# A change to a kernel

A Trainium2 kernel in raw Bass. Each change is traced through the code before it is run; then its result is given, and at the end why.

## The inputs

From the reference program:

~~~python
kernel_name = 'mk_gps_d1_gnn_r8_c30f04'
~~~

The reference program's inputs, by name, type and shape:

~~~text
x: float32 [1250, 512]
src: int32 [20000]
dst: int32 [20000]
L0_gnn_eps: float32 []
L0_gnn_W1: float32 [512, 1024]
L0_gnn_b1: float32 [1024]
L0_gnn_g1: float32 [1024]
L0_gnn_be1: float32 [1024]
L0_gnn_W2: float32 [1024, 512]
L0_gnn_b2: float32 [512]
L0_gnn_g2: float32 [512]
L0_gnn_be2: float32 [512]
L0_mix_Wq: float32 [512, 512]
L0_mix_bq: float32 [512]
L0_mix_Wk: float32 [512, 512]
L0_mix_bk: float32 [512]
L0_mix_Wv: float32 [512, 512]
L0_mix_bv: float32 [512]
L0_mix_Wp: float32 [512, 512]
L0_mix_bp: float32 [512]
L0_ffn_hash_proj: float32 [4, 512, 64]
L0_ffn_W1: float32 [64, 512, 256]
L0_ffn_W2: float32 [64, 256, 512]
~~~

## The kernel

This version passes the check below. Parts that the changes do not touch are left out, as marked.

~~~python
import concourse.bass as bass
from concourse import mybir
from contextlib import ExitStack
F32 = mybir.dt.float32
I32 = mybir.dt.int32
U32 = mybir.dt.uint32
BF16 = mybir.dt.bfloat16
F16 = mybir.dt.float16
F32R = mybir.dt.float32r
ALU = mybir.AluOpType
ACT = mybir.ActivationFunctionType
AX = mybir.AxisListType
N = 1250
NT = 10
D = 512
HID = 1024
NE = 20000
ET = 157
WIN = 28
WKEY = NT * WIN
ATW = N + WIN
OHG = 4
SPREAD = 15
BATCH = [(0, 1), (1, 3), (3, 6), (6, 10)]
NX, NY = 9, 6
CH = [(0, 418), (418, 416), (834, 416)]
NEXP = 64
CAP = 156
def rows(i):
    return min(128, N - 128 * i)
def edge_groups():
    out, t = [], 0
    while t < ET:
        m = 1
        while m < 4 and t + m < ET:
            a, b = 128 * t, min(128 * (t + m + 1), NE)
            if N * (b * b - a * a) > 20 * NE * NE:
                break
            m += 1
        out.append((t, m))
        t += m
    return out
GRP = edge_groups()
NG = len(GRP)
def front_schedule():
    due = []
    def at(t, *step):
        due.append((t, len(due), step))
# ... lines 49 to 63 left out
    for i in range(NT):
        k = begin + pair * i
        xt = k - (3.0 if i else 1.5)
        at(xt - 1.2, "xn", i)
        at(xt, "xt", i)
# ... lines 69 to 89 left out
    for c in range(3):
        base = first + 10 * turn * c
        for i in range(NT):
# ... lines 93 to 95 left out
            at(base + turn * i, "agg", c, i)
        zb = base + (3.5 if c else 2.5)
        at((first - 7, first - 3.5, first + 9)[c], "z", c)
        at((first - 6, first - 2.5, first + 10)[c], "zr", c)
# ... lines 100 to 125 left out
GROUPS = [(0, 4), (4, 8), (8, NT)]
ARGMAX = [(0, 6), (6, NT)]
STATS = [(0, 6), (6, NT)]
def route_order():
    order = [("lgp", i) for i in range(5)]
    for i in range(6):
        order += [("rt", i), ("lgt", i)] if i < 5 else [("lgp", i), ("lgt", i), ("rt", i)]
        order += [("lgc", i), ("xac", i), ("sta", i)]
    order += [("rv", 0), ("am", 0)]
    for i in (6, 7):
        order += [("rt", i), ("xac", i)]
    for i in range(6, NT):
        order += [("lgp", i), ("lgt", i), ("lgc", i)]
    order += [("rs", 0), ("sta", 6), ("sta", 7), ("am", 1)] + [("nrm", i) for i in range(4)]
    for i in (8, 9):
        order += [("rt", i), ("xac", i)]
    order += [("pick",), ("nrm", 4), ("nrm", 5), ("sta", 8), ("sta", 9), ("rv", 1), ("rs", 1)]
    return order + [("nrm", i) for i in range(6, NT)]
def bank_plan(order):
    filled, plan = [0] * 8, {}
    def fill(key, *banks):
        for b in banks:
            filled[b] += 1
        plan[key] = [(b, filled[b]) for b in banks]
    mix, nb = 0, 0
    for step in order:
        kind = step[0]
# ... lines 153 to 168 left out
        elif kind == "agg" and step[2] == NT - 1:
            fill(("agg", step[1]), *(range(4) if step[1] == 1 else range(4, 8)))
        elif kind == "zb":
            fill(step, *(range(4, 8) if step[1] == 1 else range(4)))
        elif kind in ("flag", "z"):
            fill(step, 6 if kind == "flag" else (4, 5, 0)[step[1]])
        elif kind == "kvt":
            fill(step, 0)
        elif kind in ("m", "p"):
# ... lines 178 to 184 left out
    for t in range(4):
        keys += [("h2", t, c) for c in range(3)]
        keys += [("xat", t - 1, g) for g in range(3)] if t else []
        keys += ["hpm"] if t == 1 else []
    keys += [("xat", 3, g) for g in range(3)]
    keys += [({"lgp": "lg", "rt": "rt"}[step[0]], step[1]) for step in route_order() if step[0] in ("lgp", "rt")]
    for key in keys:
        fill(key, nb % 8)
# ... lines 193 to 195 left out
        nb += 1
    for step in expert_order():
        r = step[1]
        fill(step, {"tr": 0, "up": 2, "down": 4, "hid": 6}[step[0]] + r % 2)
    return plan
def expert_order():
    order = [("tr", 0)]
    for r in range(32):
        order += [("tr", r + 1)] if r + 1 < 32 else []
        order.append(("up", r))
        order += [("down", r - 1)] if r >= 2 else []
        order.append(("hid", r))
        order += [("down", 0)] if r == 0 else []
    return order + [("down", 31)]
def gnn_mix_moe(nc, x_in, edg_in, chk_in, low_in, w1g, w2g, wqkvp, hp_in, vec_in, brow_in, cst_in, we_in, out):
    xn_d = nc.dram_tensor("xn_rows", [N, D], F32, kind="Internal").ap()
    xx_d = nc.dram_tensor("xx_rows", [N, D], F32, kind="Internal").ap()
    y_d = nc.dram_tensor("y_rows", [2 * N, D], F32, kind="Internal").ap()
    with ExitStack() as ctx:
        def sb(name, shape, dt=F32):
            return ctx.enter_context(nc.sbuf_tensor(name, shape, dt))
        def sem(name):
            return ctx.enter_context(nc.semaphore("s_" + name))
        mm, transpose = nc.tensor.matmul, nc.tensor.transpose
        V, A, G = nc.vector, nc.scalar, nc.gpsimd
        SPLIT, END = 20240, 44204
        cuts = [0, 5000, 10000, SPLIT, 27896, 32896, 36992, END]
        with ExitStack() as names:
            ROUND = [names.enter_context(nc.sbuf_tensor(f"ROUND_{q}", [128, cuts[q + 1] - cuts[q]], F32R))
                     for q in range(len(cuts) - 1)]
        BIG1 = sb("BIG1", [128, SPLIT])
        BIG2 = sb("BIG2", [128, END - SPLIT])
        def big(first, size):
            return BIG1[:, first:first + size] if first < SPLIT else BIG2[:, first - SPLIT:first - SPLIT + size]
        def rounded(first, size):
            q = max(k for k in range(len(ROUND)) if cuts[k] <= first)
            return ROUND[q][:, first - cuts[q]:first - cuts[q] + size]
        def by(ap, k):
            return ap.rearrange("p (k n) -> p k n", k=k)
        XA = sb("XA", [128, NT, D])
        CST = sb("CST", [128, 743])
        VEC = sb("VEC", [128, 45])
        XG4 = sb("XG4", [128, D])
        KSUM = sb("KSUM", [128, D])
        KVB = sb("KVB", [128, 4, 128])
        KSB = sb("KSB", [128, 4, 128])
        KS32 = sb("KS32", [128, 4, 32])
        EDG = sb("EDG", [128, 2, ET], I32)
        LOROW = sb("LOROW", [1, NG], I32)
        FLAG = sb("FLAG", [1, 4])
        FLAGI = sb("FLAGI", [1, 4], I32)
        EST = sb("EST", [128, 4])
        DC = sb("DC", [128, 2])
        IC = sb("IC", [128, 2], I32)
        ST = sb("ST", [128, NT, 6])
        MV = sb("MV", [128, NT, 2])
        RR = sb("RR", [128, NT])
        NM = sb("NM", [128, NT])
        RP1 = sb("RP1", [128, NT])
        BST = sb("BST", [128, 2, 3, 6])
        BMV = sb("BMV", [128, 2, 8])
        NBQ = sb("NBQ", [128, 4])
        BQ1 = sb("BQ1", [128, 4])
        OPE = sb("OPE", [128, 1])
        EPS = sb("EPS", [128, 1])
        TRIB = sb("TRIB", [128, 128], BF16)
        ONEB = sb("ONEB", [128, 128], BF16)
        TIDX = sb("TIDX", [128, 32], I32)
        SCIDX = sb("SCIDX", [128, 32], I32)
        PS = ctx.enter_context(nc.psum_tensor("PS", [128, 8, 512], F32))
        IDN = CST[:, 0:128]
        TRI = CST[:, 128:256]
        IOTA = CST[:, 256:544]
        BD = CST[:, 544:672]
        VAL = CST[:, 672:682]
        AID = CST[:, 682:702]
        ONE = CST[:, 742:743]
# ... lines 273 to 276 left out
        XT, HTL, HTH = by(big(XT0, 5000), 4), by(rounded(XT0, 5000), 4), by(rounded(XT0 + 5000, 5000), 4)
        HTHf = HTH.bitcast(F32)
        XN, XNL, XNH = by(big(XN0, 5120), NT), by(rounded(XN0, 5120), NT), by(rounded(XN0 + 5120, 5120), NT)
        XNHf, XNLf = XNH.bitcast(F32), XNL.bitcast(F32)
        AT16 = by(big(AT0, 6390).bitcast(F16), NT)
        ATR = [rounded(AT0 + 6400 + 418 * s, 418) for s in range(3)]
        QT = by(big(QT0, 5000), 4)
        QZL, QZH = by(rounded(QT0, 5000), 4), by(rounded(RW0, 5000), 4)
        QZHf = QZH.bitcast(F32)
        GTS = by(big(KK0, 2048), 4)
        TMP = by(big(TM0, 2048), 4)
        WV = by(big(TM0, 2048), 4)
        WK, WQ = by(big(RW0, 2048), 4), by(big(RW0 + 2048, 2048), 4)
        PHI = [TMP[:, 0, :], TMP[:, 2, :], big(KK0, 512), big(KK0 + 512, 512)]
        BK, BP = big(BR0, 512), KSB[:, :, :].rearrange("p r e -> p (r e)")
        KEYOH = big(XT0 + 5000, OHG * 2 * WKEY).bitcast(F16).rearrange("p (g m w) -> p g m w", g=OHG, m=4)
        SRCOH = big(XT0 + 7240, OHG * 256).bitcast(F16).rearrange("p (g m w) -> p g m w", g=OHG, m=4)
        KEYF, SMF, NSM = (big(XT0 + 8264 + ET * q, ET) for q in range(3))
        IOTA16 = big(XT0 + 8740, 144).bitcast(F16)
        DIF = by(big(XT0 + 8884, 512).bitcast(F16), 8)
        WP = by(big(OH0, 2048), 4)
        CHK = by(big(KK0, 2 * ET).bitcast(I32), 2)
        SELB = big(XT0 + 9868, 128)
        KBI, REL, ORD = (big(XT0 + 9396 + ET * q, ET) for q in range(3))
        FRWi = big(KK0 + 2 * ET, ET)[0:1, :].bitcast(I32)
        ZR = [XG4[:, 0:418], KVB[:, :, :].rearrange("p r e -> p (r e)")[:, 0:418], XG4[:, 0:418]]
        ML, MH = by(rounded(AT0, 2048), 4), by(rounded(AT0 + 2048, 2048), 4)
# ... lines 304 to 314 left out
        HP = by(big(XT0 + 5000, 1024), 4)
        ZERO = KVB[:, :, :].rearrange("p r e -> p (r e)")
        XNF = XN
        GXW = big(TM0, 512)
        OHW = big(TM0 + 512, 256)
        IOTAW = IOTA[:, 0:250]
        TM2 = by(big(40720, 2048), 4)
        RB = big(42768, 1152)
        XX = [TM2[:, 0, :], XG4[:, :], *(a[:, :, :].rearrange("p r e -> p (r e)") for a in (KSB, KVB))]
        RT = big(XT0, 4608)
        LG = big(41232, 2560).rearrange("p (a e) -> p a e", a=4 * NT)
        WIN1, WIN2 = (big(43792 + 160 * q, 160).rearrange("p (i a b) -> p i a b", i=NT, a=4) for q in range(2))
        IOTB, REV = big(44112, 32).bitcast(BF16), big(44144, 32).bitcast(BF16)
        AHL = big(44176, 20).bitcast(BF16)
        AHI, ALO = AHL[:, 0:20], AHL[:, 20:40]
        S1 = big(18312, 1928)
        off = [0]
        def scr(n):
            off[0] += n
            return S1[:, off[0] - n:off[0]]
        IOTAQ = scr(64).bitcast(F16)
        BEFORE = scr(16).rearrange("p (a b) -> p a b", a=4)
        SAME = scr(20)
        MX, IR, RANK = scr(40), scr(40), scr(40)
        PICK = scr(80).rearrange("p (i k h) -> p i k h", i=NT, k=2)
        REST = scr(20)
        SEL = scr(10).bitcast(BF16)
        SELI, ODDI = scr(20).bitcast(I32), scr(20).bitcast(I32)
        ODD, SIGN, BASE, PAIR = scr(20), scr(20), scr(20), scr(20)
        RAW, POSf, QS = scr(20), scr(20), scr(20)
        QP = scr(10).bitcast(F16)
        OHS = scr(320).bitcast(BF16).rearrange("p (i e) -> p i e", i=NT)
        EQB = scr(768).bitcast(BF16).rearrange("p (a e) -> p a e", e=NEXP)
        OHE = RT[:, 0:640].bitcast(BF16).rearrange("p (i k e) -> p i k e", i=NT, k=2)
        PRD = RT[:, 640:1920].rearrange("p (i k e) -> p i k e", i=NT, k=2)
        LQ = RT[:, 1920:3200].bitcast(BF16).rearrange("p (a q) -> p a q", a=20)
        RP, RPH, RPL = (RT[:, 3200 + 320 * q:3520 + 320 * q].bitcast(BF16).rearrange("p (a r) -> p a r", a=20)
                        for q in range(3))
        VIDX = RT[:, 4200:4264].rearrange("p (a r) -> p a r", a=2)
        RT5 = [RT[:, q:q + D] for q in range(0, 4608, D)]
        XG = [TM2[:, 0, :], TM2[:, 1, :], TM2[:, 2, :], XG4[:, :], *RT5[0:NX - 4]]
        HG = S1[:, 900:1412].rearrange("p (s d) -> p s d", s=2)
        HT = TM2[:, 3, :].rearrange("p (s d) -> p s d", s=2)
        XTT = [a[:, :, :].rearrange("p r e -> p (r e)") for a in (KSB, KVB)]
        YS = [RB[:, 0:512], RB[:, 512:1024], *RT5[NX - 4:NX + NY - 6]]
        YL = big(6024, 10240).rearrange("p (i a d) -> p i a d", i=NT, a=2)
        yv = y_d.rearrange("(t a) d -> t a d", a=2)
        ring = [big(q, 2048) for q in [6024, 16264, *range(8072, 14217, 2048), *range(20240, 38673, 2048)]]
        NR = len(ring)
        def slot(e):
            return e if e < NR else slot(2 * ((e - NR) // 2) + (e - NR) % 2)
        order = front_schedule()
        plan = bank_plan(order)
        ro = expert_order()
        def at_of(key):
            return plan[key][0]
        full = [sem(f"full{b}") for b in range(8)]
        moved = [sem(f"moved{b}") for b in range(8)]
        sd_row = [sem(f"d_row{i}") for i in range(NT)]
        sd_edg, sd_cst, sd_vec, sd_brow, sd_w1, sd_hp, sd_w2, sd_yz, sd_out = (
            sem("d_" + n) for n in ("edg", "cst", "vec", "brow", "w1", "hp", "w2", "yz", "out"))
        sd_w = {n: sem("d_w" + n) for n in "kvqp"}
        sd_xxs = [sem(f"d_xxs{q}") for q in range(4)]
        sd_we = [sem(f"d_we{q}") for q in range(NR)]
        sd_xg = [sem(f"d_xg{q}") for q in range(NX)]
        sd_ys = [sem(f"d_ys{q}") for q in range(NY)]
        (s_pool, s_key, s_dif, s_oh, s_soa, s_sod, s_koh, s_st, s_sq, s_rr, s_xn, s_xh, s_xl, s_res0, s_kr, s_ke,
         s_phi, s_ksum, s_g, s_ope, s_qr, s_qe, s_q, s_atr, s_agg, s_hth, s_htl, s_qz, s_qzl,
         s_kvt, s_mh) = (
            sem(n) for n in ("pool", "key", "dif", "oh", "soa", "sod", "koh", "st", "sq", "rr", "xn", "xh", "xl", "res0",
                             "kr", "ke", "phi", "ksum", "g", "ope", "qr", "qe", "q", "atr",
                             "agg", "hth", "htl", "qz", "qzl", "kvt", "mh"))
        (s_link, s_w1h, s_w1s, s_w2s, s_nv, s_ns, s_nb, s_relu, s_h1h, s_h1s, s_rv, s_rs, s_nrm, s_nrm2, s_sel, s_par, s_lgz, s_ohs, s_lq,
         s_tidx, s_res, s_most) = (
            sem(n) for n in ("link", "w1h", "w1s", "w2s", "nv", "ns", "nb", "relu", "h1h", "h1s", "rv", "rs", "nrm", "nrm2", "sel",
                             "par", "lgz", "ohs", "lq", "tidx", "res", "most"))
        fu = {n: sem("fu_" + n) for n in
              ("load", "idx", "w", "row", "xt", "xc", "up", "gelu", "down", "yc", "sc", "xg", "ys", "hid", "dve", "tab", "end")}
        ra = {n: sem("ra_" + n) for n in ("one", "sum", "end", "x", "t", "u", "s")}
        ra.update({n: fu[n] for n in ("idx", "row", "dve")})
        M2 = CAP - 64
        EX = big(20240, 2048)
        L2 = big(22288, 20 * M2).rearrange("p (a q) -> p a q", a=20)
        R2F = big(24336, 20 * NEXP).rearrange("p (a e) -> p a e", a=20)
        V2 = big(26384, NEXP)[0:M2, :]
        V3 = big(26448, NEXP)[0:M2, :]
        T2 = big(26512, NEXP)[0:M2, :].bitcast(I32)
        S2 = big(26576, NEXP)[0:M2, :].bitcast(I32)
        IT, IS = big(26640, 1)[0:M2, :].bitcast(I32), big(26641, 1)[0:M2, :].bitcast(I32)
        DSTC, SRCC = EDG[:, 1, :], EDG[:, 0, :]
        NKEY = {"key": 1, "bad": 2, "flag": 3}
        TILES = [0] + [t + m for t, m in GRP]
        SRC_ON_ACT = [g % 3 != 0 for g in range(NG)]
        def stored(sems, last, n):
            return [(sems[q % n], 16 * (q // n + 1)) for q in range(max(0, last - n + 1), last + 1)]
        def conv_free(j):
            if j % NT == NT - 1:
                b, use = plan["agg", j // NT][3]
                return full[b], use
            return s_agg, (j // NT) * (NT - 1) + j % NT + 1
        def end_of_experts(eng):
            eng.wait_ge(s_res, 1)
            b, use = at_of(("down", 31))
            eng.wait_ge(full[b], use)
            for sm, value in stored(sd_ys, 31, NY):
                eng.wait_ge(sm, value)
        def tensor(pe):
            def products(o, ah, al, bh, bl, first, last):
                mm(o, ah, bh, start=first, stop=False)
                mm(o, ah, bl, start=False, stop=False)
                return mm(o, al, bh, start=False, stop=last)
            def bank(key):
                b, use = at_of(key)
                if use > 1:
                    pe.wait_ge(moved[b], use - 1)
                return b, use
            for step in order:
# ... lines 432 to 475 left out
                elif kind == "atm":
                    g, (b, use) = step[1], bank(("at", step[1]))
                    t0, m = GRP[g]
                    if SRC_ON_ACT[g]:
                        pe.wait_ge(s_soa, sum(SRC_ON_ACT[:g + 1]))
                    else:
                        pe.wait_ge(s_sod, TILES[g + 1] - sum(GRP[q][1] for q in range(g) if SRC_ON_ACT[q]))
                    for q in range(m):
# ... lines 484 to 587 left out
            def rows_of_x(f):
                pe.wait_ge(s_res0, NT)
                for g, (a, e) in enumerate(GROUPS):
                    b, use = bank(("xat", f, g))
                    for i in range(a, e):
                        ins = transpose(PS[:, b, 128 * (i - a):128 * (i - a) + rows(i)], XA[0:rows(i), i, 128 * f:128 * f + 128],
                                        IDN[0:rows(i), 0:rows(i)])
                    ins.then_inc(full[b], 1)
# ... lines 596 to 620 left out
            for step in route_order():
                kind = step[0]
                if kind in ("lgp", "lgt"):
# ... lines 624 to 628 left out
                    b, use = at_of(("lg", i))
                    for t in range(3) if kind == "lgp" else (3,):
                        bx, ux = at_of(("xat", t, g))
                        pe.wait_ge(moved[bx], ux)
                        ins = mm(PS[0:n, b, 0:256], H2[:, t, 128 * i:128 * i + n], HP[:, t, :], start=(t == 0), stop=(t == 3))
                    if kind == "lgt":
                        ins.then_inc(full[b], 1)
                elif kind == "rt":
                    i, n, (b, use) = step[1], rows(step[1]), bank(step)
                    bx, ux = at_of(("xat", 3, i // 4))
# ... lines 639 to 659 left out
                mm(PS[:, b, 0:32], LQ[:, j, :], RPH[:, j, :], start=(j == 0), stop=False)
                ins = mm(PS[:, b, 0:32], LQ[:, j, :], RPL[:, j, :], start=False, stop=(j == 19))
            ins.then_inc(full[b], 1)
            b, use = at_of("most")
            pe.wait_ge(moved[b], use - 1)
            pe.wait_ge(s_most, 1)
            transpose(PS[0:1, b, 0:128], EST[:, 3:4], IDN).then_inc(full[b], 1)
            for step in ro:
                kind, r, (b, use) = step[0], step[1], at_of(step)
                s = r % 2
                pe.wait_ge(moved[b], use - 1)
                if kind == "tr":
                    pe.wait_ge(sd_xg[r % NX], 16 * (r // NX + 1))
                    for k in range(4):
                        ins = transpose(PS[:, b, 128 * k:128 * k + 128], XG[r % NX][:, 128 * k:128 * k + 128], IDN)
                elif kind == "up":
                    bt, ut = at_of(("tr", r))
                    pe.wait_ge(moved[bt], ut)
                    for j in range(2):
                        e = 2 * r + j
                        pe.wait_ge(sd_we[e % NR], 16 * (e // NR + 1))
                    for k in range(4):
                        for j in range(2):
                            buf = ring[slot(2 * r + j)]
                            ins = mm(PS[64 * j:64 * j + 64, b, 0:256], XTT[s][:, 128 * k + 64 * j:128 * k + 64 * j + 64],
                                     buf[:, 256 * k:256 * k + 256], start=(k == 0), stop=(k == 3))
                elif kind == "hid":
                    bu, uu = at_of(("up", r))
                    pe.wait_ge(moved[bu], uu)
                    for f2 in range(2):
                        ins = transpose(PS[:, b, 128 * f2:128 * f2 + 128], HG[:, s, 128 * f2:128 * f2 + 128], IDN)
                else:
                    bh, uh = at_of(("hid", r))
                    pe.wait_ge(moved[bh], uh)
                    for f2 in range(2):
                        for j in range(2):
                            buf = ring[slot(2 * r + j)]
                            ins = mm(PS[64 * j:64 * j + 64, b, :], HT[:, s, 128 * f2 + 64 * j:128 * f2 + 64 * j + 64],
                                     buf[:, 1024 + 512 * f2:1024 + 512 * f2 + 512], start=(f2 == 0), stop=(f2 == 1))
                ins.then_inc(full[b], 1)
            end_of_experts(pe)
            most = pe.value_load(FLAGI[0:1, 1:2], min_val=0, max_val=2 * N)
            with pe.If(most >= 64):
                full_pe(pe)
        def vector(dve):
            done = [0]
            def link(ins):
                done[0] += 1
                ins.then_inc(s_link, 1)
                dve.wait_ge(s_link, done[0])
            KBIi, SMIi = KBI.bitcast(I32), ORD.bitcast(I32)
            dve.wait_ge(sd_cst, 16)
            V.tensor_copy(IOTA16, IOTA).then_inc(s_oh, 1)
            dve.wait_ge(s_pool, 1)
            for step in order:
# ... lines 715 to 741 left out
                elif kind == "st":
                    i, n = step[1], rows(step[1])
                    dve.wait_ge(sd_row[i], 16)
                    link(V.bn_stats(ST[0:n, i, :], XA[0:n, i, :]))
                    V.bn_aggr(MV[0:n, i, :], ST[0:n, i, :]).then_inc(s_st, 1)
                elif kind == "rr":
# ... lines 748 to 789 left out
                elif kind == "ata":
# ... lines 791 to 794 left out
                    if g:
                        bp, up = at_of(("at", g - 1))
                        dve.wait_ge(moved[bp], up)
                    else:
                        dve.wait_ge(s_pool, 2)
                    dve.wait_ge(full[b], use)
# ... lines 801 to 809 left out
                elif kind == "xl":
                    i, n = step[1], rows(step[1])
                    dve.wait_ge(s_xh, i + 1)
                    if i < NT - 1:
                        dve.wait_ge(s_g, i + 1)
                    else:
                        b, use = plan["gts"][3]
                        dve.wait_ge(full[b], use)
# ... lines 818 to 880 left out
                elif kind == "pa":
                    i, n, (b, use) = step[1], rows(step[1]), at_of(("p", step[1]))
                    dve.wait_ge(full[b], use)
                    V.scalar_tensor_tensor(XA[0:n, i, :], XA[0:n, i, :], RP1[0:n, i:i + 1], PS[0:n, b, :], ALU.mult,
                                           ALU.add).then_inc(moved[b], 1)
                elif kind == "w1l":
# ... lines 887 to 889 left out
            def residual(i):
                n, (b, use) = rows(i), at_of(("p", i))
                dve.wait_ge(moved[b], use)
                V.scalar_tensor_tensor(XA[0:n, i, :], XA[0:n, i, :], NM[0:n, i:i + 1], BP[0:n, :], ALU.add,
                                       ALU.add).then_inc(s_res0, 1)
            def norm(t, s, m, key, buf, gam, bet):
# ... lines 896 to 908 left out
            for t in range(8):
# ... lines 910 to 917 left out
                V.tensor_tensor(W2L[:, t, :], W2[:, t, :], W2Hf[:, t, :], ALU.subtract).then_inc(s_w2s, 1)
                for q in ([t - 1] if t else []) + ([7] if t == 7 else []):
                    for c, (o, w) in enumerate(CH):
                        dve.wait_ge(s_h1h, 3 * q + c + 1)
                        ins = V.tensor_tensor(H1L[q][:, o:o + w], H1[q][:, o:o + w], H1Hf[q][:, o:o + w], ALU.subtract)
                    ins.then_inc(s_h1s, 1)
            def add_x(f):
                for g, (a, e) in enumerate(GROUPS):
                    o, w = 128 * a, min(128 * e, N) - 128 * a
                    b, use = at_of(("xat", f, g))
                    dve.wait_ge(full[b], use)
                    dve.wait_ge(s_relu, 9 + f if f < 3 else 12 + g)
                    V.tensor_tensor(H2[:, f, o:o + w], H2[:, f, o:o + w], PS[:, b, 0:w], ALU.add).then_inc(moved[b], 1)
            V.tensor_copy(TRIB[:, :], TRI).then_inc(s_ohs, 1)
# ... lines 932 to 952 left out
            def pick():
# ... lines 954 to 968 left out
                dve.wait_ge(s_sel, 1)
                b, use = at_of(("rt", NT - 1))
                dve.wait_ge(full[b], use)
                link(V.tensor_tensor(OHE, IOTB.unsqueeze(1).unsqueeze(1).broadcast_to([128, NT, 2, NEXP]),
                                     SEL.rearrange("p (i k) -> p i k", i=NT).unsqueeze(3).broadcast_to([128, NT, 2, NEXP]),
                                     ALU.is_equal))
                V.tensor_tensor(OHS, OHE[:, :, 0, :], OHE[:, :, 1, :], ALU.add).then_inc(s_ohs, 1)
# ... lines 976 to 986 left out
            for step in route_order():
                kind = step[0]
                if kind == "am":
# ... lines 990 to 992 left out
                    dve.wait_ge(moved[b], use)
                    wide = [128, 4 * (e - a), NEXP]
                    link(V.tensor_reduce(MX[:, m].unsqueeze(2), LG[:, m, :], AX.X, ALU.max))
                    eq = EQB[:, 0:4 * (e - a), :]
# ... lines 997 to 999 left out
                elif kind == "sta":
                    i, n, (b, use) = step[1], rows(step[1]), at_of(("rt", step[1]))
                    dve.wait_ge(moved[b], use)
                    link(V.bn_stats(ST[0:n, i, :], XA[0:n, i, :]))
                    V.bn_aggr(MV[0:n, i, :], ST[0:n, i, :]).then_inc(s_st, 1)
                elif kind == "rv":
# ... lines 1006 to 1015 left out
            for q, (i, e) in enumerate(((0, 8), (8, NT))):
                b, use = at_of(f"below{q}")
                before = PS[:, b, 0:64 * (e - i)].rearrange("p (i e) -> p i e", e=NEXP).unsqueeze(2).broadcast_to(
                    [128, e - i, 2, NEXP])
                dve.wait_ge(full[b], use)
                V.tensor_tensor(PRD[:, i:e, :, :], OHE[:, i:e, :, :], before, ALU.mult).then_inc(moved[b], 1)
# ... lines 1022 to 1043 left out
            for step in ro:
                kind, r, (b, use) = step[0], step[1], at_of(step)
                if kind == "hid":
                    dve.wait_ge(full[b], use)
                    if r >= 2:
                        bd, ud = at_of(("down", r - 2))
                        dve.wait_ge(full[bd], ud)
                    V.tensor_copy(HT[:, r % 2, :], PS[:, b, 0:256]).then_inc(moved[b], 1)
                elif kind == "down":
                    dve.wait_ge(full[b], use)
                    if r >= NY:
                        dve.wait_ge(sd_ys[r % NY], 16 * (r // NY))
                    V.tensor_copy(YS[r % NY], PS[:, b, :]).then_inc(moved[b], 1)
            end_of_experts(dve)
            most = dve.value_load(FLAGI[0:1, 1:2], min_val=0, max_val=2 * N)
            with dve.If(most >= 64):
                full_dve(dve)
            for i in range(NT):
                n = rows(i)
                dve.wait_ge(sd_row[i], 32)
                link(V.tensor_tensor(YL[0:n, i, 0, :], YL[0:n, i, 0, :], YL[0:n, i, 1, :], ALU.add))
                V.scalar_tensor_tensor(YL[0:n, i, 0, :], YL[0:n, i, 0, :], 0.5, XA[0:n, i, :], ALU.mult,
                                       ALU.add).then_inc(s_res, 1)
        def scalar(act):
            act.dma_start(CST[:, :], cst_in[:, 0:743]).then_inc(sd_cst, 16)
            act.dma_start(WK, wqkvp[0].rearrange("(k p) n -> p k n", p=128)).then_inc(sd_w["k"], 16)
            act.dma_start(VEC[:, :], vec_in[:, :]).then_inc(sd_vec, 16)
            act.dma_start(BK, brow_in[:, 0:512]).then_inc(sd_brow, 16)
            act.dma_start(BP, brow_in[:, 512:1024]).then_inc(sd_brow, 16)
            act.dma_start(SELB, cst_in[:, 743:871]).then_inc(sd_brow, 16)
            act.dma_start(WQ, wqkvp[2].rearrange("(k p) n -> p k n", p=128)).then_inc(sd_w["q"], 16)
            act.dma_start(WP, wqkvp[3].rearrange("(k p) n -> p k n", p=128)).then_inc(sd_w["p"], 16)
            for step in order:
                kind = step[0]
                if kind == "sq":
                    q = slice(*BATCH[step[1]])
                    act.wait_ge(s_st, BATCH[step[1]][1])
                    if step[1] == 0:
                        act.wait_ge(s_pool, 2)
                    A.activation(RR[:, q], MV[:, q, 1], ACT.Sqrt, bias=EPS[:, 0:1]).then_inc(s_sq, 1)
                elif kind == "xn":
                    i, n = step[1], rows(step[1])
                    act.wait_ge(s_rr, 1 + sum(i >= b for _, b in BATCH[:-1]))
                    A.activation(XN[0:n, i, :], XA[0:n, i, :], ACT.Identity, bias=NM[0:n, i:i + 1],
                                 scale=RR[0:n, i:i + 1]).then_inc(s_xn, 1)
                elif kind == "xtc":
# ... lines 1090 to 1131 left out
                elif kind == "qact":
# ... lines 1133 to 1136 left out
                    if m < 2:
                        act.wait_ge(s_phi, NT)
                        act.wait_ge(s_ope, 3)
                    else:
                        act.wait_ge(s_q, m - 1)
                    act.wait_ge(full[b], use)
# ... lines 1143 to 1174 left out
            def norm(t, m, buf):
                act.wait_ge(s_nv, t + 1)
                A.activation(m[:, 3:4], m[:, 2:3], ACT.Sqrt).then_inc(s_ns, 1)
                act.wait_ge(s_nb, t + 1)
                for a, e in GROUPS if t == 11 else [(0, NT)]:
                    part = buf[:, 128 * a:min(128 * e, N)]
                    A.activation(part, part, ACT.Relu, bias=m[:, 7:8], scale=m[:, 5:6]).then_inc(s_relu, 1)
            for t in range(8):
# ... lines 1183 to 1186 left out
                norm(t, BMV[:, t % 2, :], H1[t])
                for q in ([t - 1] if t else []) + ([7] if t == 7 else []):
                    act.wait_ge(s_relu, q + 1)
                    if q >= 5:
# ... lines 1191 to 1200 left out
            for step in route_order():
# ... lines 1202 to 1208 left out
                elif kind == "xac":
                    i, n, (b, use) = step[1], rows(step[1]), at_of(("rt", step[1]))
                    act.wait_ge(full[b], use)
                    A.copy(XA[0:n, i, :], PS[0:n, b, :]).then_inc(moved[b], 1)
                elif kind == "rs":
                    a, e = STATS[step[1]]
                    act.wait_ge(s_rv, step[1] + 1)
                    A.activation(RR[:, a:e], RR[:, a:e], ACT.Sqrt).then_inc(s_rs, 1)
                elif kind == "nrm":
# ... lines 1218 to 1221 left out
                    if i >= 4:
                        act.wait_ge(sd_xxs[i % 4], 16 * (i // 4))
                    A.activation(XX[i % 4][0:n, :], XA[0:n, i, :], ACT.Identity, bias=NM[0:n, i:i + 1],
                                 scale=RR[0:n, i:i + 1]).then_inc(s_nrm2, 1)
                    act.wait_ge(s_nrm2, i + 1)
                    act.dma_start(xx_d[128 * i:128 * i + n, :], XX[i % 4][0:n, :]).then_inc(sd_xxs[i % 4], 16)
            for step in ro:
                kind, r, (b, use) = step[0], step[1], at_of(step)
                s = r % 2
                if kind == "tr":
                    act.wait_ge(full[b], use)
                    if r >= 2:
                        bu, uu = at_of(("up", r - 2))
                        act.wait_ge(full[bu], uu)
                    A.copy(XTT[s][:, :], PS[:, b, :]).then_inc(moved[b], 1)
                elif kind == "up":
                    act.wait_ge(full[b], use)
                    if r >= 2:
# ... lines 1240 to 1254 left out
        def gpsimd(pool):
# ... lines 1256 to 1260 left out
            for step in order:
                kind = step[0]
                if kind == "phi":
# ... lines 1264 to 1266 left out
                    if i == 0:
                        G.tensor_copy(KSUM[:, :], u).then_inc(s_ksum, 1)
                    else:
                        pool.wait_ge(s_ksum, i)
                        G.tensor_tensor(KSUM[0:n, :], KSUM[0:n, :], u, ALU.add).then_inc(s_ksum, 1)
# ... lines 1272 to 1280 left out
            def gather_pair(r):
                G.indirect_dma_start(out=XG[r % NX], out_offset=None, in_=xx_d[:, :],
                                     in_offset=bass.IndirectOffsetOnAxis(ap=TIDX[:, r:r + 1], axis=0),
                                     bounds_check=N - 1, oob_is_err=False).then_inc(sd_xg[r % NX], 16)
            def scatter_pair(r):
                b, use = at_of(("down", r))
                pool.wait_ge(moved[b], use)
                G.indirect_dma_start(out=y_d[:, :], out_offset=bass.IndirectOffsetOnAxis(ap=SCIDX[:, r:r + 1], axis=0),
                                     in_=YS[r % NY], in_offset=None, bounds_check=2 * N - 1,
                                     oob_is_err=False).then_inc(sd_ys[r % NY], 16)
            step = [0]
            def chain(ins):
                step[0] += 1
                ins.then_inc(s_par, 1)
                pool.wait_ge(s_par, step[0])
# ... lines 1296 to 1309 left out
                gather_pair(r)
            b, use = at_of("slots")
            pool.wait_ge(moved[b], use)
            pool.wait_ge(sd_yz, 16 * 20)
            for r in range(32):
                if r + NX < 32:
                    b, use = at_of(("tr", r))
                    pool.wait_ge(full[b], use)
                    gather_pair(r + NX)
                if r != 1:
                    scatter_pair(max(r - 1, 0))
            scatter_pair(31)
            end_of_experts(pool)
            most = pool.value_load(FLAGI[0:1, 1:2], min_val=0, max_val=2 * N)
            with pool.If(most >= 64):
                full_pool(pool)
        def sync(sp):
            def load_expert(e):
                sp.dma_start(ring[slot(e)], we_in[e]).then_inc(sd_we[e % NR], 16)
            sp.dma_start(EDG[:, :, :], edg_in.rearrange("p (a t) -> p a t", a=2)).then_inc(sd_edg, 16)
            sp.dma_start(CHK[:, 0:2, :], chk_in.rearrange("p (a t) -> p a t", a=2)).then_inc(sd_edg, 16)
            for i in range(NT):
                n = rows(i)
                sp.dma_start(XA[0:n, i, :], x_in[128 * i:128 * i + n, :]).then_inc(sd_row[i], 16)
                if i == 2:
                    sp.dma_start(LOROW[:, :], low_in[:, 0:NG]).then_inc(sd_edg, 16)
                    sp.dma_start(FRWi, low_in[:, NG:NG + ET]).then_inc(sd_edg, 16)
            sp.wait_ge(s_q, 12)
            sp.dma_start(WV, wqkvp[1].rearrange("(k p) n -> p k n", p=128)).then_inc(sd_w["v"], 16)
            sp.wait_ge(s_key, NKEY["flag"])
            for b, use in plan["agg", 2]:
                sp.wait_ge(full[b], use)
            far = sp.value_load(FLAGI[0:1, 0:1], min_val=0, max_val=2000)
            with sp.If(far >= WIN):
                wide_sp(sp)
            sp.dma_start(big(XN0, 4096), w1g[:, :]).then_inc(sd_w1, 16)
            b, use = at_of(("kvt",))
            sp.wait_ge(full[b], use)
            sp.dma_start(W2, w2g.rearrange("(k p) n -> p k n", p=128)).then_inc(sd_w2, 16)
            sp.wait_ge(s_pool, 5)
            for i in range(20):
                n = min(128, 2 * N - 128 * i)
                sp.dma_start(y_d[128 * i:128 * i + n, :], ZERO[0:n, :]).then_inc(sd_yz, 16)
            b, use = at_of(("h1", 7, 2))
            sp.wait_ge(full[b], use)
            sp.dma_start(HP, hp_in.rearrange("(k p) n -> p k n", p=128)).then_inc(sd_hp, 16)
            load_expert(0)
            load_expert(1)
            b, use = at_of(("h2", 3, 2))
            sp.wait_ge(full[b], use)
            for e in range(2, NR):
                load_expert(e)
            for r in range(32):
                b, use = at_of(("down", r))
                for e in (NR + 2 * r, NR + 2 * r + 1):
                    if e < NEXP:
                        sp.wait_ge(full[b], use)
                        load_expert(e)
            end_of_experts(sp)
            most = sp.value_load(FLAGI[0:1, 1:2], min_val=0, max_val=2 * N)
            with sp.If(most >= 64):
                full_sp(sp)
            for i in range(NT):
                n = rows(i)
                sp.dma_start(YL[0:n, i, :, :], yv[128 * i:128 * i + n, :, :]).then_inc(sd_row[i], 16)
        def wide_dve(eng):
            n = [0]
            def link(ins):
                n[0] += 1
                ins.then_inc(ra["dve"], 1)
                eng.wait_ge(ra["dve"], n[0])
            for i in range(NT):
                m = rows(i)
                V.tensor_tensor(XNF[0:m, i, :], XNLf[0:m, i, :], XNHf[0:m, i, :], ALU.add).then_inc(ra["x"], 1)
            for i in range(NT):
                m = rows(i)
# ... lines 1386 to 1407 left out
        def wide_sp(eng):
            for i in range(NT):
                m = rows(i)
                eng.wait_ge(ra["x"], i + 1)
                eng.dma_start(xn_d[128 * i:128 * i + m, :], XNF[0:m, i, :]).then_inc(ra["s"], 16)
            eng.wait_ge(ra["s"], 16 * NT)
            eng.wait_ge(ra["end"], 1)
        def wide_pool(eng):
            eng.wait_ge(ra["s"], 16 * NT)
            with eng.Fori(0, ET):
                eng.wait_ge(ra["idx"], 1)
                eng.sem_clear(ra["idx"])
                G.indirect_dma_start(out=GXW, out_offset=None, in_=xn_d[:, :],
                                     in_offset=bass.IndirectOffsetOnAxis(ap=IC[:, 0:1], axis=0)).then_inc(fu["xg"], 16)
                eng.drain().then_inc(ra["row"], 1)
        def wide_pe(eng):
# ... lines 1424 to 1444 left out
        def take(eng, name, value):
            eng.wait_ge(fu[name], value)
            eng.sem_clear(fu[name])
        def full_dve(eng):
            n = [0]
            def link(ins):
                n[0] += 1
                ins.then_inc(fu["dve"], 1)
                eng.wait_ge(fu["dve"], n[0])
            link(V.tensor_scalar(QS, POSf, -64.0, None, ALU.add))
            link(V.tensor_tensor(L2, IOTA[:, 0:M2].unsqueeze(1).broadcast_to([128, 20, M2]),
                                 QS.unsqueeze(2).broadcast_to([128, 20, M2]), ALU.is_equal))
            link(V.tensor_tensor(R2F, IOTA[:, 0:NEXP].unsqueeze(1).broadcast_to([128, 20, NEXP]),
                                 SEL.unsqueeze(2).broadcast_to([128, 20, NEXP]), ALU.is_equal))
            link(V.tensor_tensor(R2F, R2F, AID.unsqueeze(2).broadcast_to([128, 20, NEXP]), ALU.mult))
            V.memset(DC[:, 0:1], 0.0).then_inc(fu["tab"], 1)
            take(eng, "up", 1)
            link(V.tensor_copy(V2, PS[0:M2, 0, 0:NEXP]))
            link(V.tensor_scalar(V3, V2, 1.0, -1.0, ALU.max, ALU.add))
            link(V.tensor_copy(T2, V3))
# ... lines 1465 to 1468 left out
            eng.sem_clear(fu["dve"])
            with eng.Fori(0, NEXP) as e:
                n[0] = 0
                link(V.tensor_copy(IT, T2[:, bass.ds(e, 1)]))
# ... lines 1473 to 1477 left out
                V.tensor_copy(XTT[0][:, :].rearrange("p (k n) -> p k n", k=4)[:, :, 0:M2],
                              PS[:, 0, :].rearrange("p (k n) -> p k n", k=4)[:, :, 0:M2]).then_inc(fu["xc"], 1)
                take(eng, "down", 1)
                V.tensor_copy(YS[0][0:M2, :], PS[0:M2, 4, :]).then_inc(fu["yc"], 1)
                take(eng, "sc", 1)
            V.memset(DC[:, 1:2], 0.0).then_inc(fu["end"], 1)
        def full_pool(eng):
            with eng.Fori(0, NEXP):
                take(eng, "idx", 1)
                G.indirect_dma_start(out=XG[0][0:M2, :], out_offset=None, in_=xx_d[:, :],
                                     in_offset=bass.IndirectOffsetOnAxis(ap=IT, axis=0)).then_inc(fu["xg"], 16)
                eng.drain().then_inc(fu["row"], 1)
                take(eng, "yc", 1)
                G.indirect_dma_start(out=y_d[:, :], out_offset=bass.IndirectOffsetOnAxis(ap=IS, axis=0),
                                     in_=YS[0][0:M2, :], in_offset=None, bounds_check=2 * N - 1,
                                     oob_is_err=False).then_inc(fu["ys"], 16)
                eng.drain().then_inc(fu["sc"], 1)
        def full_sp(eng):
            with eng.Fori(0, NEXP) as e:
                take(eng, "load", 1)
                eng.dma_start(EX[:, :], we_in[bass.ds(e, 1), :, :].rearrange("a p n -> (a p) n")).then_inc(fu["w"], 16)
            take(eng, "end", 1)
        def full_act(eng):
            with eng.Fori(0, NEXP):
                take(eng, "gelu", 1)
                A.activation(HT[:, 0, 0:2 * M2], PS[:, 2, 0:2 * M2], ACT.Gelu).then_inc(fu["hid"], 1)
        def full_pe(eng):
            take(eng, "tab", 1)
            for j in range(20):
                last = mm(PS[0:M2, 0, 0:NEXP], L2[:, j, :], R2F[:, j, :], start=(j == 0), stop=(j == 19))
            last.then_inc(fu["up"], 1)
            with eng.Fori(0, NEXP):
                take(eng, "row", 1)
                for k in range(4):
# ... lines 1512 to 1522 left out
                for f2 in range(2):
                    last = mm(PS[0:M2, 4, :], HT[:, 0, M2 * f2:M2 * f2 + M2],
                              EX[:, 1024 + 512 * f2:1024 + 512 * f2 + 512], start=(f2 == 0), stop=(f2 == 1))
                last.then_inc(fu["down"], 1)
        block = ctx.enter_context(nc.Block())
        block.sync(lambda eng: sync(eng))
# ... lines 1529 to 1549 left out
def kernel(**inputs):
# ... lines 1551 to 1555 left out
    def tiles(a):
        return a.reshape(ET, 128).T
# ... lines 1558 to 1567 left out
    def cols(a):
        return a.reshape(-1, 128).T
# ... lines 1570 to 1587 left out
    for name, a in arrays.items():
        a = np.ascontiguousarray(a)
        ins[f"in_{name}"] = a
        args.append(nc.dram_tensor(f"in_{name}", a.shape, _mybir.dt.from_np(a.dtype), kind="ExternalInput").ap())
    out = nc.dram_tensor("out_0", (N, D), _mybir.dt.float32, kind="ExternalOutput").ap()
# ... lines 1593 to 1596 left out
~~~

## The check

Each version is built for the chip and then run in the instruction-level simulator with its race detector on. The run must end, and the outputs must be finite and agree with the reference within bounds. A version can fail by a data race, a semaphore race, a deadlock, NaN or inf, wrong values, a read of memory that it has not written, or a refusal by the build. The simulator fills memory that was never written with NaN and refuses most reads of bytes that still belong to an earlier tile. The race detector takes semaphore waits and drains, with what follows from them, as order. Queue order serves between TensorE's matmuls and transposes, except in the row-tile case below; on another engine it does not order a compute instruction's write after an earlier compute instruction's read, whatever the distance. It also counts as data races, when nothing orders them, two engines on one PSUM bank and 32-partition quadrant, reads included; two matmuls from different row tiles of one tiling mode into one bank and quadrant; and two Pool instructions in which different Q7 cores both read or both write the same 16 partitions, the cores being counted from each operand's start partition. A wait on an engine's compute instruction covers its earlier compute instructions. Most reads of SBUF or PSUM bytes last written under another tensor's name are refused, padding included.

## Change 1, to the kernel above

~~~diff
--- before.py
+++ after.py
@@ -211,6 +211,7 @@
     xn_d = nc.dram_tensor("xn_rows", [N, D], F32, kind="Internal").ap()
     xx_d = nc.dram_tensor("xx_rows", [N, D], F32, kind="Internal").ap()
     y_d = nc.dram_tensor("y_rows", [2 * N, D], F32, kind="Internal").ap()
+    xa_d = nc.dram_tensor("xa_rows", [8 * 128, D], F32, kind="Internal").ap()
     with ExitStack() as ctx:
         def sb(name, shape, dt=F32):
             return ctx.enter_context(nc.sbuf_tensor(name, shape, dt))
@@ -360,7 +361,10 @@
         YL = big(6024, 10240).rearrange("p (i a d) -> p i a d", i=NT, a=2)
         yv = y_d.rearrange("(t a) d -> t a d", a=2)
         ring = [big(q, 2048) for q in [6024, 16264, *range(8072, 14217, 2048), *range(20240, 38673, 2048)]]
+        ring += [XA[:, 4 * q:4 * q + 4, :].rearrange("p i d -> p (i d)") for q in range(2)]
         NR = len(ring)
+        NPR = NR // 2
+        HALVED = [NPR, 31]
         def slot(e):
             return e if e < NR else slot(2 * ((e - NR) // 2) + (e - NR) % 2)
         order = front_schedule()
@@ -375,7 +379,8 @@
             sem("d_" + n) for n in ("edg", "cst", "vec", "brow", "w1", "hp", "w2", "yz", "out"))
         sd_w = {n: sem("d_w" + n) for n in "kvqp"}
         sd_xxs = [sem(f"d_xxs{q}") for q in range(4)]
-        sd_we = [sem(f"d_we{q}") for q in range(NR)]
+        sd_we = [sem(f"d_we{q}") for q in range(NPR)]
+        sd_half, sd_xas, sd_xal = sem("d_half"), sem("d_xas"), sem("d_xal")
         sd_xg = [sem(f"d_xg{q}") for q in range(NX)]
         sd_ys = [sem(f"d_ys{q}") for q in range(NY)]
         (s_pool, s_key, s_dif, s_oh, s_soa, s_sod, s_koh, s_st, s_sq, s_rr, s_xn, s_xh, s_xl, s_res0, s_kr, s_ke,
@@ -675,9 +680,10 @@
                 elif kind == "up":
                     bt, ut = at_of(("tr", r))
                     pe.wait_ge(moved[bt], ut)
-                    for j in range(2):
-                        e = 2 * r + j
-                        pe.wait_ge(sd_we[e % NR], 16 * (e // NR + 1))
+                    if r in HALVED:
+                        pe.wait_ge(sd_half, 32 * (HALVED.index(r) + 1))
+                    else:
+                        pe.wait_ge(sd_we[r % NPR], 32 * (r // NPR + 1))
                     for k in range(4):
                         for j in range(2):
                             buf = ring[slot(2 * r + j)]
@@ -691,6 +697,8 @@
                 else:
                     bh, uh = at_of(("hid", r))
                     pe.wait_ge(moved[bh], uh)
+                    if r in HALVED:
+                        pe.wait_ge(sd_we[r % NPR], 32 * (r // NPR + 1))
                     for f2 in range(2):
                         for j in range(2):
                             buf = ring[slot(2 * r + j)]
@@ -1061,6 +1069,7 @@
             for i in range(NT):
                 n = rows(i)
                 dve.wait_ge(sd_row[i], 32)
+                dve.wait_ge(sd_xal, 32)
                 link(V.tensor_tensor(YL[0:n, i, 0, :], YL[0:n, i, 0, :], YL[0:n, i, 1, :], ALU.add))
                 V.scalar_tensor_tensor(YL[0:n, i, 0, :], YL[0:n, i, 0, :], 0.5, XA[0:n, i, :], ALU.mult,
                                        ALU.add).then_inc(s_res, 1)
@@ -1325,7 +1334,10 @@
                 full_pool(pool)
         def sync(sp):
             def load_expert(e):
-                sp.dma_start(ring[slot(e)], we_in[e]).then_inc(sd_we[e % NR], 16)
+                sp.dma_start(ring[slot(e)], we_in[e]).then_inc(sd_we[e // 2 % NPR], 16)
+            def load_half(e, h):
+                sp.dma_start(ring[slot(e)][:, 1024 * h:1024 * h + 1024],
+                             we_in[e][:, 1024 * h:1024 * h + 1024]).then_inc(sd_we[e // 2 % NPR] if h else sd_half, 16)
             sp.dma_start(EDG[:, :, :], edg_in.rearrange("p (a t) -> p a t", a=2)).then_inc(sd_edg, 16)
             sp.dma_start(CHK[:, 0:2, :], chk_in.rearrange("p (a t) -> p a t", a=2)).then_inc(sd_edg, 16)
             for i in range(NT):
@@ -1357,14 +1369,36 @@
             load_expert(1)
             b, use = at_of(("h2", 3, 2))
             sp.wait_ge(full[b], use)
-            for e in range(2, NR):
+            for e in range(2, NR - 2):
                 load_expert(e)
-            for r in range(32):
-                b, use = at_of(("down", r))
-                for e in (NR + 2 * r, NR + 2 * r + 1):
-                    if e < NEXP:
-                        sp.wait_ge(full[b], use)
-                        load_expert(e)
+            for i in range(8):
+                b, use = at_of(("rt", i))
+                sp.wait_ge(moved[b], use)
+                sp.dma_start(xa_d[128 * i:128 * i + 128, :], XA[:, i, :]).then_inc(sd_xas, 16)
+            sp.wait_ge(sd_xas, 16 * 8)
+            sp.wait_ge(s_nrm2, 8)
+            load_expert(NR - 2)
+            load_expert(NR - 1)
+            for r in range(NPR, 32):
+                if r == NPR:
+                    b, use = at_of(("up", 0))
+                    sp.wait_ge(full[b], use)
+                    load_half(2 * r, 0)
+                    load_half(2 * r + 1, 0)
+                b, use = at_of(("down", r - NPR))
+                sp.wait_ge(full[b], use)
+                if r in HALVED:
+                    for h in range(0 if r > NPR else 1, 2):
+                        load_half(2 * r, h)
+                        load_half(2 * r + 1, h)
+                else:
+                    load_expert(2 * r)
+                    load_expert(2 * r + 1)
+            b, use = at_of(("down", 26))
+            sp.wait_ge(full[b], use)
+            for q in range(2):
+                sp.dma_start(XA[:, 4 * q:4 * q + 4, :],
+                             xa_d[512 * q:512 * q + 512, :].rearrange("(i p) d -> p i d", p=128)).then_inc(sd_xal, 16)
             end_of_experts(sp)
             most = sp.value_load(FLAGI[0:1, 1:2], min_val=0, max_val=2 * N)
             with sp.If(most >= 64):
~~~

### Trace

**Step 1. The hunks, in order.**
- `xa_d`: a new Internal DRAM tensor, [1024, 512] F32.
- `ring += [XA[:, 4 * q:4 * q + 4, :]...]`: two more slots inside XA. `NR` changes, and `NPR` and `HALVED` are new.
- Semaphores: `sd_we` now has NPR entries. `sd_half`, `sd_xas` and `sd_xal` are new.
- PE `up`: waits per pair on `sd_half` or `sd_we`. PE `down`: an extra `sd_we` wait for pairs in HALVED.
- DVE tail: `wait_ge(sd_xal, 32)`.
- SP: `load_expert` increments the pair semaphore, and `load_half` is new. Eight stores of XA go to `xa_d`, slots NR-2 and NR-1 are loaded, the reload loop is rewritten, and XA is restored.

**Step 2. Slot numbers.** The old ring has 6024, 16264, then 8072, 10120, 12168, 14216, then ten from 20240 to 38672: 16 slots. Now NR=18, NPR=9 and HALVED=[9, 31]. `slot(18)` = slot(0), `slot(37)` = slot(19) = slot(1), and `slot(63)` = slot(45) = slot(27) = 9. The rule is e mod 18, and since 18 is even, pair r uses slots 2(r%9) and 2(r%9)+1. Pair 31 uses slots 8 and 9. The semaphore index `e // 2 % NPR` equals r%9, which agrees with `sd_we[r % NPR]`.

**Step 3. Shape and legality of the new slots.** XA is [128, 10, 512] F32. The slices 0:4 and 4:8 flatten to 2048 contiguous elements per partition, as wide as the `big(q, 2048)` slots. Matmul reads them as a F32 moving operand from SBUF, as it does the others. Partitions stay in dim 0. The bytes are written and read under the name XA, so there is no foreign-name read.

**Step 4. Do the pair semaphores count correctly?** Pair 0: experts 0 and 1 add 32 to `sd_we[0]`, and `up` 0 waits 32*(0+1)=32. Pair 9: first halves add 32 to `sd_half`, and `up` 9 waits 32*(0+1)=32. Second halves raise `sd_we[0]` to 64, and `down` 9 waits 32*(9//9+1)=64. Pair 18: 96 against 32*3. Pair 27: 128 against 32*4. Pair 31: `sd_half` reaches 64 against 32*2, and `sd_we[4]` has pairs 4, 13, 22 and 31, so 128 against 32*4. Every wait needs the full total.

**Step 5. Can a later DMA fill an earlier wait?** The Trainium skill (DMA: Bandwidth & Descriptors) warns that two DMAs in flight on one semaphore can satisfy a lower threshold. Here both members of a pair are awaited together, at the full sum. The next pair on that semaphore is issued after `full` of `down` r-9, and PE passed its own `sd_we` wait before that matmul. For `sd_half`, pair 31's increments follow `down` 22, well after `up` 9. No wait is ambiguous.

**Step 6. Is the early half load of pair 9 a write over live weights?** SP waits `full` of `("up", 0)`, then writes `[:, 0:1024]` of slots 0 and 1. `up` reads `buf[:, 256 * k:256 * k + 256]` for k=0..3, exactly columns 0 to 1023. `down` 0 reads from 1024 on. The second halves follow `full` of `("down", 0)` because `range(1, 2)` comes after that wait. The two column ranges are disjoint, so `down` 0 is undisturbed.

**Step 7. The reload loop.** r=9 is above. r=10 waits `down` 1 and loads experts 20 and 21 into slots 2 and 3, those of pair 1. r=20 waits `down` 11 and loads slots 4 and 5, those of pairs 2, 11 and 20. r=31 waits `down` 22, and `range(0, 2)` loads both halves of 62 and 63 into slots 8 and 9. The initial `range(2, NR - 2)` is 2..15, the same places and the same gate on `("h2", 3, 2)` as before. Experts 16 and 17 come separately, so all 64 are loaded once.

**Step 8. Saving XA.** For i=0..7, rows(i)=128, so each source is fully written. `xac` writes `XA[0:n, i, :]` and increments `moved[b]` of `("rt", i)`. SP waits for that use before the store. Could another engine's increment of the same bank meet it? `pe.wait_ge(moved[b], use - 1)` in `bank(step)` precedes each refill, so uses are serial on the banks whose lines are printed. The saved value is the one the tail reads: `sta` only reads XA, and `nrm` writes `XX`.

**Step 9. Overwriting XA with experts 16 and 17: who may still read it?**
- The stores: `sp.wait_ge(sd_xas, 16 * 8)` is the whole count, 128.
- `nrm` 0..7: `s_nrm2` is incremented per activation in order, and SP waits 8. The later `xx_d` store reads XX, not XA.
- `sta` on DVE: `nrm` 6 comes after `rs` 1 on ACT, which waits `s_rv` 2, and DVE raises that after `sta` 9 in its program. So reads of XA 0..7 are behind it.
- `rows_of_x` transposes: `xac` waited on a later PE increment, and the semaphore wait covers PE's earlier instructions.
- `residual` and `pa` precede these through `s_res0`.

No printed reader is left loose.

**Step 10. Deadlock from the longer SP program?** SP now waits for `rt` 0..7 and `nrm` 7. PE's routing needs HP and H2; HP is issued before, in SP order. ACT's and DVE's routing steps, as printed, wait on nothing that SP issues later. The zeroing of `y_d` also precedes. PE `up` 8 needs experts 16 and 17, which need only routing. `down` 9 needs `down` 0. The waits go backwards in time and the circle does not close.

**Step 11. Restoring XA.** Slots 16 and 17 serve r%9=8: pairs 8, 17 and 26; 35 does not exist. SP waits `full` of `("down", 26)`, after which `up` and `down` of pair 26 have read both slots, and the DMA writes of 52 and 53 had landed since PE waited `sd_we[8]` at 96. The DRAM read follows the stores by the `sd_xas` wait. Address: store row 128*i+p; restore of q=1 takes rows 512..1023 as "(i p) d", giving i=4..7 in order. Blocks 8 and 9 are not touched.

**Step 12. The tail.** DVE waits `sd_xal` for 32, the sum of both restores, before `scalar_tensor_tensor` reads XA. SP issues the restores before `end_of_experts(sp)`, which does not depend on DVE's tail beyond the earlier `s_res` count. YL covers 6024..16263 and is loaded after `down` 31, as it was. The `most >= 64` branch, where printed, uses 20240 and up, XG, YS, HT and XTT, among others such as POSf, QS, SEL and DC; none is XA.

**Step 13. Counts and space.** SBUF does not grow, since the slots reuse XA. Semaphores go from 16 to 9 for `sd_we` plus three new, a net fall. New DMA runs are 2 KiB to 8 KiB over 128 partitions, far below 65,535 descriptors per engine.

**Step 14. Weighing.** No fault was found. The riskiest new access is the load of experts 16 and 17 over XA, closed by `sp.wait_ge(s_nrm2, 8)` together with `sp.wait_ge(sd_xas, 16 * 8)`. What remains open is a left-out reader of XA. The forecast is that the version passes.

Verdict before the run: it passes the check (chance of passing: 88 in 100).

### Result

The version passed the check. It also gave the right result on a Trainium2 chip.

## Why change 1 passed

A near version failed with a data race:

~~~text
RaceCondition: Single-core race (core 0)
WRITE(XA) without proper synchronization with prior op WRITE(XA) that updates s_d_we8 to 80, but this WRITE only waited on s_d_we8 >= 64. Both are SDMA packets (numbered per (queue, engine) ring, over the whole run, in the order their producers registered them): prior is packets on HWDGE queue of SP (qSPDynamicHW) engines 0,1,2,3,4,5,6,7,8,9,10,11,12,13,14,15 (#100 on engine 0); current is packets on HWDGE queue of SP (qSPDynamicHW) engines 0,1,2,3,4,5,6,7,8,9,10,11,12,13,14,15 (#114 on engine 0): same ring (engine 0), but no packet from #100 up to (not including) #114 carries DMB or WB, and a [cut]
[cut]
~~~

From that version to this one:

~~~diff
--- before.py
+++ after.py
@@ -1395,4 +1395,6 @@
                     load_expert(2 * r)
                     load_expert(2 * r + 1)
+            b, use = at_of(("down", 26))
+            sp.wait_ge(full[b], use)
             for q in range(2):
                 sp.dma_start(XA[:, 4 * q:4 * q + 4, :],
~~~

The fragile place is the restore of XA from `xa_d`. The two new ring slots lie in XA and serve pairs 8, 17 and 26. Each pair adds 32 to `sd_we[8]`, so the totals are 32, 64 and 96, and 80 is the load of expert 52, the first of pair 26.

The added lines take `at_of(("down", 26))` and wait on its `full`. PE reaches that increment only after `up` 26 waited for 96 on `sd_we[8]`, so both loads have landed and both slots have been read before SP writes XA again.

Without them, SP's last wait before the restore is for `down` 22. That covers `up` 17 and its wait for 64, but nothing of pair 26. The message says exactly this: the earlier XA write "updates s_d_we8 to 80", while the restore "only waited on s_d_we8 >= 64". Both are SP DMAs on the same ring. The message does not accept the ring as order, and the Trainium skill (DMA: Bandwidth & Descriptors) says that two DMAs through one engine and queue are not ordered in their writes; only the completion semaphore orders them. By the code, the restore could also overwrite weights that `up` 26 and `down` 26 still read; the printed part of the message does not name that pair.

The trace in hindsight. The forecast was right. Step 11 decided it: it names pair 26 as the last user of slots 16 and 17, the wait on `down` 26, and 96 on `sd_we[8]`. The recount agrees: 16 + 2 slots, 9 pair semaphores, 128 for pair 31. Step 9 rests on a left-out increment of `s_rv` and on left-out calls of `rows_of_x`. Step 12 takes the first count of `s_res` as coming before the tail, also from left-out lines. The pass settles for the checker that no left-out reader of XA races with experts 16 and 17. Step 14 named a different access as the riskiest, though step 11 had already closed the one the near version broke.

To carry over. When a live buffer is lent to a DMA ring and later restored, find the last load that lands in it and check that the issuing engine waits for that load and its readers. A later DMA on the same queue is not ordered behind it.
